# A change to a kernel

A Trainium2 kernel in Tile for eight cores. Each change is traced through the code before it is run; then its result is given, and at the end why.

## The inputs

From the reference program:

~~~python
kernel_name = 'mk_macaron_d1_jaxref_r8_c6a4de'
~~~

The reference program's inputs, by name, type and shape, before any split over the cores:

~~~text
L0_attn_x: bfloat16 [8, 1024, 128]
L0_attn_Wq: bfloat16 [128, 128]
L0_attn_Wk: bfloat16 [128, 128]
L0_attn_Wv: bfloat16 [128, 128]
L0_attn_Wo: bfloat16 [128, 128]
L0_attn_bo: bfloat16 [128]
L0_ffn_Wg: bfloat16 [8, 128, 512]
L0_ffn_Wu: bfloat16 [8, 128, 512]
L0_ffn_Wd: bfloat16 [8, 512, 128]
~~~

## The kernel

This version passes the check below. Lines that stand in the diff are not repeated here, as marked.

~~~python
import concourse.bass as bass
from concourse import mybir
BF = mybir.dt.bfloat16
F32 = mybir.dt.float32
ACTF = mybir.ActivationFunctionType
OP = mybir.AluOpType
# ... lines 7 to 16 stand in the diff
        self.ins, self.out = ins, outs[0]
    def run(self):
# ... lines 19 to 264 stand in the diff
~~~

## The check

Each version is built for the chip and then run in the instruction-level simulator with its race detector on. The run must end, and the outputs must be finite and agree with the reference within bounds. A version can fail by a data race, a semaphore race, a deadlock, NaN or inf, wrong values, a read of memory that it has not written, or a refusal by the build. The simulator fills memory that was never written with NaN and refuses most reads of bytes that still belong to an earlier tile. Tile gives a tile its slot at its first write; tiles of one tag take their slots in the order in which the code first writes them, while other ready work may be reordered; a deadlock over slots is found when the kernel is built.

## Change 1, to the kernel above

~~~diff
--- before.py
+++ after.py
@@ -7,10 +7,102 @@
 AX = mybir.AxisListType
 GROUPS = [list(range(8))]
 SHARD = ("core_a", "core_b", "hbm")
-T = 512
-NT = 4
+EPS = 1e-5
 def input_shard_spec():
     return {"L0_attn_x": (SHARD, None, None)}
+class Bank:
+    def __init__(self, idx):
+        self.idx, self.free_at = idx, 0.0
+class PT:
+    def __init__(self, cls, shape, dtype, nm):
+        self.cls, self.shape, self.dtype, self.nm = cls, shape, dtype, nm
+        self.left, self.bank, self.t, self.end = 0, None, None, 0.0
+    def __getitem__(self, k):
+        return self.t[k]
+class Op:
+    def __init__(self, alts, due, deps, alloc, uses, nm):
+        self.alts, self.due, self.alloc, self.uses, self.nm = alts, due, alloc, uses, nm
+        self.deps = [d for d in deps if d is not None]
+        self.start = self.end = self.eng = None
+        self.nleft, self.succ = 0, []
+class Sched:
+    LAT = {"PE": 0.2, "ACT": 0.152, "DVE": 0.15, "POOL": 0.1}
+    SAME = {"PE": 0.0, "ACT": 0.1, "DVE": 0.127, "POOL": 0.1}
+    def __init__(self, classes):
+        self.ops = []
+        self.classes = {c: [Bank(i) for i in idx] for c, idx in classes.items()}
+    def op(self, eng, dur, due, fn, deps=(), alloc=None, uses=(), nm="", alt=None):
+        alts = {eng: (dur, fn, 0.0)}
+        if alt:
+            alts[alt[0]] = alt[1:]
+        uses = list(uses) + ([alloc] if alloc else [])
+        o = Op(alts, due, deps, alloc, uses, nm)
+        for p in uses:
+            p.left += 1
+        self.ops.append(o)
+        return o
+    def run(self, make):
+        ops = self.ops
+        for i, o in enumerate(ops):
+            o.i = i
+            o.nleft = len(o.deps)
+            for d in o.deps:
+                d.succ.append(o)
+        free = {e: 0.0 for e in self.LAT}
+        cand = {o.i: o for o in ops if o.nleft == 0}
+        order = []
+        while cand:
+            best = None
+            for e in free:
+                opts = []
+                for o in cand.values():
+                    if e not in o.alts:
+                        continue
+                    dur, fn, pen = o.alts[e]
+                    r = pen
+                    for d in o.deps:
+                        r = max(r, d.end + pen + (self.SAME[e] if d.eng == e else self.LAT[d.eng]))
+                    bank = None
+                    if o.alloc is not None:
+                        fs = [b for b in self.classes[o.alloc.cls] if b.free_at is not None]
+                        if not fs:
+                            continue
+                        bank = min(fs, key=lambda b: b.free_at)
+                        r = max(r, bank.free_at)
+                    opts.append((r, o, bank, dur))
+                if not opts:
+                    continue
+                t = max(free[e], min(x[0] for x in opts))
+                r, o, bank, dur = min((x for x in opts if x[0] <= t + 1e-9), key=lambda x: (x[1].due, x[1].i))
+                if best is None or (t, o.due) < (best[0], best[2].due):
+                    best = (t, e, o, bank, dur)
+            assert best is not None, "stuck"
+            t, e, o, bank, dur = best
+            o.start, o.end, o.eng = t, t + dur, e
+            free[e] = o.end
+            if o.alloc is not None:
+                o.alloc.bank = bank
+                bank.free_at = None
+            for p in o.uses:
+                p.left -= 1
+                p.end = max(p.end, o.end + self.LAT[e])
+                if p.left == 0:
+                    p.bank.free_at = p.end
+            del cand[o.i]
+            order.append(o)
+            for s in o.succ:
+                s.nleft -= 1
+                if s.nleft == 0:
+                    cand[s.i] = s
+        assert len(order) == len(ops)
+        order.sort(key=lambda o: o.start)
+        self.order = order
+        for o in order:
+            if o.alloc is not None:
+                o.alloc.t = make(o.alloc)
+            fn = o.alts[o.eng][1]
+            if fn is not None:
+                fn()
 class Kernel:
     def __init__(self, tc, ins, outs):
         self.tc, self.nc = tc, tc.nc
@@ -19,246 +111,424 @@
         tc = self.tc
         with (
             tc.sbuf_pool(name="const", bufs=1) as self.const,
-            tc.sbuf_pool(name="work", bufs=2) as self.work,
-            tc.sbuf_pool(name="hid", bufs=4) as self.hid,
-            tc.sbuf_pool(name="sc", bufs=6) as self.scp,
-            tc.psum_pool(name="pg", bufs=2) as self.pg,
-            tc.psum_pool(name="pu", bufs=2) as self.pu,
-            tc.psum_pool(name="pacc", bufs=1) as self.pacc,
-            tc.psum_pool(name="pa", bufs=3) as self.pa,
+            tc.sbuf_pool(name="work", bufs=1) as self.work,
+            tc.psum_pool(name="ps", bufs=1) as self.ps,
         ):
-            self.body()
-    def body(self):
-        self.load()
-        self.constants()
-        xn1 = [None, None]
-        x1 = [None, None]
-        x2 = [None, None]
-        xn1[0] = self.layernorm(self.x[0], "A")
-        self.attn_weights()
-        acc = self.ffn(xn1[0])
-        xn1[1] = self.layernorm(self.x[1], "B")
-        x1[0] = self.residual(acc, self.x[0])
-        x2[0], xn3 = self.attention(0, x1[0])
-        acc = self.ffn(xn1[1])
-        x1[1] = self.residual(acc, self.x[1])
-        x2[1], xn3b = self.attention(1, x1[1])
-        acc = self.ffn(xn3)
-        self.finish(0, acc, x2[0])
-        acc = self.ffn(xn3b)
-        self.finish(1, acc, x2[1])
+            self.load()
+            with tc.manual_schedule():
+                self.body()
     def load(self):
-        nc, ins = self.nc, self.ins
-        x = ins["L0_attn_x"]
-        self.x = []
-        for h in range(2):
-            t = self.const.tile([128, NT, 128], BF, name=f"x{h}")
-            self.x.append(t)
-        src = x.rearrange("b (h c p) e -> (b h) p c e", h=2, c=NT, p=128)
-        nc.sync.dma_start(out=self.x[0][:], in_=src[0])
+        nc, ins, const = self.nc, self.ins, self.const
+        x = ins["L0_attn_x"].rearrange("b (c p i) e -> p (b c) i e", c=4, i=2)
+        self.x = const.tile([128, 4, 2, 128], BF, name="x")
         wg, wu, wd = ins["L0_ffn_Wg"], ins["L0_ffn_Wu"], ins["L0_ffn_Wd"]
-        self.wg = self.const.tile([128, 8, 512], BF, name="wg")
-        self.wu = self.const.tile([128, 8, 512], BF, name="wu")
-        self.wd = self.const.tile([128, 8, 4, 128], BF, name="wd")
-        self.wa = self.const.tile([128, 4, 128], BF, name="wa")
-        self.bo = self.const.tile([128, 128], F32, name="bo")
-        self.bo_b = self.const.tile([128, 128], BF, name="bo_b")
+        self.wg = const.tile([128, 8, 512], BF, name="wg")
+        self.wu = const.tile([128, 8, 512], BF, name="wu")
+        self.wd = const.tile([128, 8, 4, 128], BF, name="wd")
+        self.wa = const.tile([128, 4, 128], BF, name="wa")
+        self.bo = const.tile([128, 128], BF, name="bo")
+        nc.sync.dma_start(out=self.x[:, 0:1], in_=x[:, 0:1])
         for k, (a, b) in enumerate([(0, 1), (1, 2), (2, 4), (4, 8)]):
-            nc.scalar.dma_start(out=self.wg[:, a:b], in_=wg[a:b].rearrange("e h f -> h e f"))
+            e1 = nc.scalar if k == 0 else nc.sync
+            e1.dma_start(out=self.wg[:, a:b], in_=wg[a:b].rearrange("e h f -> h e f"))
             nc.sync.dma_start(out=self.wu[:, a:b], in_=wu[a:b].rearrange("e h f -> h e f"))
-            nc.gpsimd.dma_start(out=self.wd[:, a:b], in_=wd[a:b].rearrange("e (c f) h -> f e c h", f=128))
-            if k == 0:
-                nc.sync.dma_start(out=self.x[1][:], in_=src[1])
-                for i, nm in enumerate(["Wq", "Wk", "Wv", "Wo"]):
-                    nc.gpsimd.dma_start(out=self.wa[:, i], in_=ins["L0_attn_" + nm][:, :])
-                nc.gpsimd.dma_start(out=self.bo_b[:], in_=ins["L0_attn_bo"][:].partition_broadcast(128))
+            nc.sync.dma_start(out=self.wd[:, a:b], in_=wd[a:b].rearrange("e (f k) h -> f e k h", k=4))
+            if k == 1:
+                nc.sync.dma_start(out=self.x[:, 1:2], in_=x[:, 1:2])
+        nc.sync.dma_start(out=self.x[:, 2:4], in_=x[:, 2:4])
+        for i, nm in enumerate(["Wq", "Wk", "Wv", "Wo"]):
+            nc.sync.dma_start(out=self.wa[:, i], in_=ins["L0_attn_" + nm][:, :])
+        nc.sync.dma_start(out=self.bo[:], in_=ins["L0_attn_bo"][:].partition_broadcast(128))
     def constants(self):
         nc, const = self.nc, self.const
+        warm = const.tile([128, 512], BF, name="warm")
+        nc.vector.memset(warm[:], 0.0)
         ident = const.tile([128, 128], F32, name="ident")
         nc.vector.memset(ident[:], 1.0)
         nc.gpsimd.affine_select(out=ident[:], in_=ident[:], compare_op=OP.is_equal, fill=0.0,
                                 base=0, pattern=[[-1, 128]], channel_multiplier=1)
+        self.neghalf = const.tile([128, 4], F32, name="neghalf")
+        nc.vector.memset(self.neghalf[:], -0.5)
+        tl = const.tile([128, 4], BF, name="tl")
+        nc.scalar.activation(tl[:], self.neghalf[:], ACTF.Silu)
         self.identb = const.tile([128, 128], BF, name="identb")
         nc.vector.tensor_copy(self.identb[:], ident[:])
-        self.neghalf = const.tile([128, NT], F32, name="neghalf")
-        nc.vector.memset(self.neghalf[:], -0.5)
+        wp = self.ps.tile([128, 512], F32, tag="wp", name="wp", offset=7 * 2048)
+        for _ in range(10):
+            nc.tensor.matmul(wp[:], lhsT=warm[:, 0:128], rhs=warm[:], start=True, stop=True)
         self.qmask = const.tile([128, 4], F32, name="qmask")
-        nc.vector.tensor_reduce(out=self.qmask[:], in_=ident[:].rearrange("p (j h d) -> p h j d", j=4, h=4),
-                                axis=AX.XY, op=OP.add)
+        self.kmask = const.tile([128, 4], F32, name="kmask")
+        self.bdm = const.tile([128, 144], F32, name="bdm")
+        self.tri = const.tile([128, 4, 128], BF, name="tri")
+        self.vaug = [const.tile([128, 2, 16, 9], BF, name=f"vaug{q}") for q in range(4)]
         bd = const.tile([128, 16], F32, name="bd")
-        nc.vector.tensor_reduce(out=bd[:], in_=ident[:].rearrange("p (h d) -> p h d", d=8), axis=AX.X, op=OP.add)
-        self.bdm = const.tile([128, 16, 9], F32, name="bdm")
-        nc.vector.tensor_copy(self.bdm[:], bd[:].unsqueeze(2).broadcast_to([128, 16, 9]))
-        self.vaug = []
-        for h in range(2):
-            v = const.tile([128, NT, 16, 9], BF, name=f"vaug{h}")
-            nc.gpsimd.memset(v[:], 1.0)
-            self.vaug.append(v)
-        self.S = None
+        def masks():
+            nc.vector.tensor_reduce(out=self.qmask[:], in_=ident[:].rearrange("p (j h d) -> p h j d", j=4, h=4),
+                                    axis=AX.XY, op=OP.add)
+            nc.vector.tensor_reduce(out=self.kmask[:], in_=ident[:].rearrange("p (j r) -> p j r", j=4),
+                                    axis=AX.X, op=OP.add)
+        def blocks():
+            nc.vector.tensor_reduce(out=bd[:], in_=ident[:].rearrange("p (h d) -> p h d", d=8), axis=AX.X, op=OP.add)
+            nc.vector.tensor_copy(self.bdm[:].rearrange("p (h n) -> p h n", n=9),
+                                  bd[:].unsqueeze(2).broadcast_to([128, 16, 9]))
+        def pool():
+            nc.gpsimd.memset(self.tri[:], 1.0)
+            nc.gpsimd.affine_select(out=self.tri[:], in_=self.tri[:], compare_op=OP.is_ge, fill=0.0, base=0,
+                                    pattern=[[0, 4], [1, 128]], channel_multiplier=-1)
+            for v in self.vaug:
+                nc.gpsimd.memset(v[:], 1.0)
+        S = self.S
+        S.op("DVE", 0.41, 10.0, masks, nm="masks")
+        S.op("DVE", 0.35, 12.0, blocks, nm="blocks")
+        S.op("POOL", 2.2, 8.0, pool, nm="poolconst")
+    def layernorm(self, x, dst, due, deps, nm, natural=False, fast=False):
+        nc, work, S = self.nc, self.work, self.S
+        st = work.tile([128, 2, 6], F32, name="st" + nm)
+        mv = work.tile([128, 2, 2], F32, name="mv" + nm)
+        rs = work.tile([128, 2], F32, name="rs" + nm)
+        xn = work.tile([128, 2, 128], BF, name="xn" + nm)
+        ps = PT("a", [128, 2, 128], BF, "lnps")
+        def stats():
+            for i in range(2):
+                nc.vector.bn_stats(out=st[:, i], in_=x[:, i])
+            for i in range(2):
+                nc.vector.bn_aggr(out=mv[:, i], in_=st[:, i])
+        def rstd():
+            nc.gpsimd.tensor_scalar_add(rs[:], mv[:, :, 1], EPS)
+            nc.gpsimd.tensor_tensor(out=rs[:], in0=rs[:], in1=self.neghalf[:, 0:2], op=OP.pow)
+        def norm(eng):
+            def go():
+                for i in range(2):
+                    eng.tensor_scalar(out=xn[:, i], in0=x[:, i], scalar1=mv[:, i, 0:1], scalar2=rs[:, i:i + 1],
+                                      op0=OP.subtract, op1=OP.mult)
+            return go
+        def tr():
+            for i in range(2):
+                nc.tensor.transpose(ps[:, i], xn[:, i], self.identb[:])
+        def evac():
+            if natural:
+                nc.scalar.copy(dst.rearrange("e (p i) -> e i p", i=2), ps[:])
+            elif fast:
+                nc.vector.tensor_copy(dst, ps[:].rearrange("e i p -> e (i p)"))
+            else:
+                nc.scalar.copy(dst, ps[:].rearrange("e i p -> e (i p)"))
+        a = S.op("DVE", 0.72, due, stats, deps, nm="stats" + nm)
+        b = S.op("POOL", 0.95, due, rstd, [a], nm="rstd" + nm)
+        c = S.op("DVE", 0.5, due, norm(nc.vector), [b], nm="xn" + nm,
+                 alt=None if fast else ("POOL", 0.55, norm(nc.gpsimd), 0.3))
+        d = S.op("PE", 0.14, due, tr, [c], alloc=ps, nm="tr" + nm)
+        return S.op("DVE" if fast else "ACT", 0.264, due, evac, [d], uses=[ps], nm="xnT" + nm)
+    STEP = 0.92
+    LAG = 6
+    HB = 20
+    SB = 7
+    def T(self, s):
+        return s * self.STEP
+    def ffn_blocks(self, blocks):
+        nc, S, work = self.nc, self.S, self.work
+        self.h = {}
+        self.sl = {}
+        mults, downs = [], []
+        n = 0
+        for b, (T, rhs, rdeps, done) in enumerate(blocks):
+            m = 512 // T
+            nt = T // 128
+            steps = 32 // m
+            acc = PT("acc", [128, nt, 128], F32, "acc")
+            first_due, last_due = self.T(n), self.T(n + steps)
+            dlist = []
+            for s in range(steps):
+                g = PT("f", [128, m, T], F32, "g")
+                u = PT("f", [128, m, T], F32, "u")
+                due = self.T(n)
+                def mm(w, p, s=s, m=m, rhs=rhs):
+                    for t in range(m):
+                        j = s * m + t
+                        lhsT = w[:, j // 4].rearrange("p (f k) -> p k f", k=4)[:, j % 4]
+                        nc.tensor.matmul(p[:, t], lhsT=lhsT, rhs=rhs, start=True, stop=True)
+                def silu(n=n, g=g, m=m, T=T):
+                    self.sl[n] = work.tile([128, m, T], BF, tag=f"s{n % self.SB}", name="s")
+                    nc.scalar.activation(self.sl[n][:], g[:], ACTF.Silu)
+                def mult(n=n, u=u, m=m, T=T):
+                    self.h[n] = work.tile([128, m, T], BF, tag=f"h{n % self.HB}", name="h")
+                    nc.vector.tensor_tensor(out=self.h[n][:], in0=u[:], in1=self.sl[n][:], op=OP.mult)
+                def down(n=n, s=s, m=m, nt=nt, acc=acc):
+                    for t in range(m):
+                        j = s * m + t
+                        for c in range(nt):
+                            nc.tensor.matmul(acc[:, c], lhsT=self.h[n][:, t, c * 128:(c + 1) * 128],
+                                             rhs=self.wd[:, j // 4, j % 4], start=(j == 0 and c == 0),
+                                             stop=(j == 31), skip_group_check=True)
+                rd = rdeps if s == 0 else []
+                og = S.op("PE", 0.263, due, lambda mm=mm, g=g: mm(self.wg, g), rd, alloc=g, nm=f"G{n}")
+                ou = S.op("PE", 0.263, due, lambda mm=mm, u=u: mm(self.wu, u), rd, alloc=u, nm=f"U{n}")
+                os = S.op("ACT", 0.478, due, silu, [og, mults[n - self.SB] if n >= self.SB else None], uses=[g],
+                          nm=f"silu{n}")
+                om = S.op("DVE", 0.602, due, mult, [ou, os, downs[n - self.HB] if n >= self.HB else None], uses=[u],
+                          nm=f"mult{n}")
+                dd = min(self.T(n + self.LAG), last_due + 2 * self.STEP)
+                od = S.op("PE", 0.264, dd, down, [om, dlist[-1] if dlist else None], alloc=acc if s == 0 else None,
+                          uses=[] if s == 0 else [acc], nm=f"D{n}")
+                mults.append(om)
+                downs.append(od)
+                dlist.append(od)
+                n += 1
+            done(acc, od)
     def attn_weights(self):
-        nc = self.nc
-        ps = self.pa.tile([128, 4, 128], BF, tag="a", name="wT_ps")
+        nc, S = self.nc, self.S
+        ps = PT("a", [128, 4, 128], BF, "wtps")
+        self.waT = self.const.tile([128, 4, 128], BF, name="waT")
+        def tr():
+            for i in range(4):
+                nc.tensor.transpose(ps[:, i], self.wa[:, i], self.identb[:])
+        a = S.op("PE", 0.27, self.T(10), tr, [self.t_start], alloc=ps, nm="wT")
+        return S.op("ACT", 0.478, self.T(10), lambda: nc.scalar.copy(self.waT[:], ps[:]), [a], uses=[ps], nm="waT")
+    def attn_in(self, q, acc, last, due):
+        nc, work, S = self.nc, self.work, self.S
+        x1 = work.tile([128, 2, 128], F32, name=f"x1_{q}")
+        x1b = work.tile([128, 2, 128], F32, name=f"x1b_{q}")
+        xnT = work.tile([128, 256], BF, name=f"xnT2_{q}")
+        a = S.op("DVE", 0.335, due, lambda: nc.vector.scalar_tensor_tensor(
+            out=x1[:], in0=acc[:], scalar=0.5, in1=self.x[:, q], op0=OP.mult, op1=OP.add),
+            [last], uses=[acc], nm=f"x1_{q}")
+        ln = self.layernorm(x1, xnT[:], due, [a], f"2_{q}", natural=True)
+        b = S.op("POOL", 0.56, due + 12.0, lambda: nc.gpsimd.tensor_tensor(
+            out=x1b[:], in0=x1[:], in1=self.bo[:].unsqueeze(1).broadcast_to([128, 2, 128]), op=OP.add),
+            [a], nm=f"x1b_{q}")
+        return x1b, b, xnT, ln
+    def attn_exp(self, qs, ctx, due, wdep):
+        nc, work, S = self.nc, self.work, self.S
+        e, ps, deps = {}, {}, []
+        for q in qs:
+            x1b, b, xnT, ln = ctx[q]
+            kq = PT("a", [128, 2, 256], F32, f"kq")
+            def proj(kq=kq, xnT=xnT):
+                for i, w in ((0, 1), (1, 0)):
+                    nc.tensor.matmul(kq[:, i], lhsT=self.waT[:, w], rhs=xnT[:], start=True, stop=True)
+            deps.append(S.op("PE", 0.263, due, proj, [ln, wdep], alloc=kq, nm=f"kq{q}"))
+            e[q] = work.tile([128, 2, 256], BF, name=f"e{q}")
+            ps[q] = kq
+        def ex():
+            for q in qs:
+                nc.scalar.activation(e[q][:], ps[q][:], ACTF.Exp)
+        o = S.op("ACT", 0.956 + 2 * 1.283, due, ex, deps, uses=list(ps.values()), nm=f"exp{qs}")
+        res = {}
+        for q in qs:
+            m = work.tile([128, 2, 256], BF, name=f"m{q}")
+            phi = work.tile([128, 2, 256], BF, name=f"phi{q}")
+            def f(q=q, m=m, phi=phi):
+                nc.vector.tensor_scalar_min(m[:], e[q][:], 1.0)
+                nc.vector.scalar_tensor_tensor(out=phi[:], in0=ps[q][:], scalar=0.0, in1=m[:], op0=OP.max, op1=OP.add)
+            res[q] = (phi, S.op("DVE", 0.93, due + 0.5, f, [o], uses=[ps[q]], nm=f"phi{q}"))
+        return res
+    def attn_core(self, q, ctx, phi, ophi, state, due0, due1, x2, xnT3):
+        nc, work, S = self.nc, self.work, self.S
+        x1b, ob, xnT, ln = ctx[q]
+        D = lambda f: due0 + (due1 - due0) * f
+        vaug = self.vaug[q]
+        vp = PT("a", [128, 2, 128], F32, "vp")
+        def vproj():
+            for c in range(2):
+                nc.tensor.matmul(vp[:, c], lhsT=xnT[:, c * 128:(c + 1) * 128], rhs=self.waT[:, 2],
+                                 start=(c == 0), stop=True, skip_group_check=True)
+        ov = S.op("PE", 0.132, D(0), vproj, [ln, self.o_waT], alloc=vp, nm=f"v{q}")
+        ova = S.op("ACT", 0.3, D(0), lambda: nc.scalar.copy(
+            vaug[:].rearrange("p c h n -> p (c h) n")[:, :, 0:8], vp[:].rearrange("p c (h d) -> p (c h) d", d=8)),
+            [ov], uses=[vp], nm=f"va{q}")
+        kx = work.tile([128, 4, 256], BF, name=f"kx{q}")
+        qx = work.tile([128, 4, 256], BF, name=f"qx{q}")
+        okx, oqx = [], []
         for i in range(4):
-            nc.tensor.transpose(ps[:, i], self.wa[:, i], self.identb[:])
-        self.waT = self.const.tile([128, 4, 128], BF, name="waT")
-        nc.vector.tensor_copy(self.waT[:], ps[:])
-    def layernorm(self, x, nm):
-        nc, work = self.nc, self.work
-        st = work.tile([128, NT, 6], F32, tag="st", name="st")
-        mv = work.tile([128, NT, 2], F32, tag="mv", name="mv")
-        for c in range(NT):
-            nc.vector.bn_stats(out=st[:, c], in_=x[:, c])
-            nc.vector.bn_aggr(out=mv[:, c], in_=st[:, c])
-        rs = work.tile([128, NT], F32, tag="rs", name="rs")
-        nc.gpsimd.tensor_scalar_add(rs[:], mv[:, :, 1], 1e-5)
-        nc.gpsimd.tensor_tensor(out=rs[:], in0=rs[:], in1=self.neghalf[:], op=OP.pow)
-        xn = work.tile([128, NT, 128], BF, tag="xn", name="xn")
-        ps = self.pa.tile([128, NT, 128], BF, tag="a", name="xnT_ps")
-        for c in range(NT):
-            nc.vector.tensor_scalar(out=xn[:, c], in0=x[:, c], scalar1=mv[:, c, 0:1], scalar2=rs[:, c:c + 1],
-                                    op0=OP.subtract, op1=OP.mult)
-            nc.tensor.transpose(ps[:, c], xn[:, c], self.identb[:])
-        xnT = work.tile([128, T], BF, tag="xnT", name="xnT", bufs=4)
-        nc.scalar.copy(xnT[:], ps[:].rearrange("p c e -> p (c e)"))
-        return xnT
-    def ffn(self, xnT):
-        nc = self.nc
-        acc = self.pacc.tile([128, NT, 128], F32, tag="acc", name="acc")
-        for j in range(32):
-            e, k = j // 4, j % 4
-            g = self.pg.tile([128, T], F32, tag="g", name="g")
-            u = self.pu.tile([128, T], F32, tag="u", name="u")
-            nc.tensor.matmul(g[:], lhsT=self.wg[:, e, k * 128:(k + 1) * 128], rhs=xnT[:], start=True, stop=True)
-            nc.tensor.matmul(u[:], lhsT=self.wu[:, e, k * 128:(k + 1) * 128], rhs=xnT[:], start=True, stop=True)
-            s = self.hid.tile([128, T], BF, tag="s", name="s")
-            nc.scalar.activation(s[:], g[:], ACTF.Silu)
-            h = self.hid.tile([128, T], BF, tag="h", name="h")
-            nc.vector.tensor_tensor(out=h[:], in0=u[:], in1=s[:], op=OP.mult)
-            for c in range(NT):
-                nc.tensor.matmul(acc[:, c], lhsT=h[:, c * 128:(c + 1) * 128], rhs=self.wd[:, e, k],
-                                 start=(j == 0 and c == 0), stop=(j == 31), skip_group_check=True)
-        return acc
-    def residual(self, acc, x):
-        x1 = self.work.tile([128, NT, 128], F32, tag="x1", name="x1")
-        self.nc.vector.scalar_tensor_tensor(out=x1[:], in0=acc[:], scalar=0.5, in1=x[:], op0=OP.mult, op1=OP.add)
-        return x1
-    def phi(self, ps, nm):
-        nc, work = self.nc, self.work
-        e = work.tile([128, T], BF, tag="e" + nm, name="e" + nm)
-        nc.scalar.activation(e[:], ps[:], ACTF.Exp)
-        m = work.tile([128, T], BF, tag="m" + nm, name="m" + nm)
-        nc.vector.tensor_scalar_min(m[:], e[:], 1.0)
-        p = work.tile([128, T], BF, tag="phi" + nm, name="phi" + nm)
-        nc.vector.scalar_tensor_tensor(out=p[:], in0=ps[:], scalar=0.0, in1=m[:], op0=OP.max, op1=OP.add)
-        return p
-    def attention(self, hf, x1):
-        nc, work, pa = self.nc, self.work, self.pa
-        xnT = self.layernorm(x1, "a")
-        x1b = work.tile([128, NT, 128], F32, tag="x1b", name="x1b")
-        nc.gpsimd.tensor_tensor(out=x1b[:], in0=x1[:], in1=self.bo_b[:].unsqueeze(1).broadcast_to([128, NT, 128]),
-                                op=OP.add)
-        qp = pa.tile([128, T], F32, tag="a", name="qp")
-        nc.tensor.matmul(qp[:], lhsT=self.waT[:, 0], rhs=xnT[:], start=True, stop=True)
-        kp = pa.tile([128, T], F32, tag="a", name="kp")
-        nc.tensor.matmul(kp[:], lhsT=self.waT[:, 1], rhs=xnT[:], start=True, stop=True)
-        vp = pa.tile([128, NT, 128], F32, tag="a", name="vp")
-        for c in range(NT):
-            nc.tensor.matmul(vp[:, c], lhsT=xnT[:, c * 128:(c + 1) * 128], rhs=self.waT[:, 2],
-                             start=(c == 0), stop=True, skip_group_check=True)
-        vaug = self.vaug[hf]
-        phik = self.phi(kp, "k")
-        phiq = self.phi(qp, "q")
-        nc.scalar.copy(vaug[:].rearrange("p c h n -> p (c h) n")[:, :, 0:8],
-                       vp[:].rearrange("p c (h d) -> p (c h) d", d=8))
-        ktp = pa.tile([128, NT, 128], BF, tag="a", name="ktp")
-        for c in range(NT):
-            nc.tensor.transpose(ktp[:, c], phik[:, c * 128:(c + 1) * 128], self.identb[:])
-        kt = work.tile([128, NT, 128], BF, tag="kt", name="kt")
-        nc.scalar.copy(kt[:], ktp[:])
-        qx = work.tile([128, 4, T], BF, tag="qx", name="qx")
-        for i in range(4):
-            nc.gpsimd.tensor_scalar(out=qx[:, i], in0=phiq[:], scalar1=self.qmask[:, i:i + 1], scalar2=1.0,
-                                    op0=OP.mult, op1=OP.mult)
-        yT = work.tile([128, T], BF, tag="yT", name="yT")
-        for pr in range(NT // 2):
-            kv = pa.tile([128, 2, 16, 9], F32, tag="a", name="kv")
-            for i in range(2):
-                c = pr * 2 + i
-                nc.tensor.matmul(kv[:, i].rearrange("p h n -> p (h n)"), lhsT=kt[:, c],
-                                 rhs=vaug[:, c].rearrange("p h n -> p (h n)"),
-                                 start=(i == 0), stop=True, skip_group_check=True)
-            kvm = work.tile([128, 2, 16, 9], F32, tag="kvm", name="kvm")
-            nc.vector.tensor_tensor(
-                out=kvm[:].rearrange("p i h n -> p i (h n)"), in0=kv[:].rearrange("p i h n -> p i (h n)"),
-                in1=self.bdm[:].rearrange("p h n -> p (h n)").unsqueeze(1).broadcast_to([128, 2, 144]), op=OP.mult)
-            sbf = [None, None]
-            for i in range(2):
-                if self.S is not None:
-                    sb = work.tile([128, 144], BF, tag="sbf", name="sbf", bufs=4)
-                    nc.gpsimd.tensor_copy(sb[:], self.S[:])
-                    sbf[i] = sb
-                Sn = work.tile([128, 144], F32, tag="S", name="S", bufs=4)
-                kvi = kvm[:, i].rearrange("p h n -> p (h n)")
-                if self.S is None:
-                    nc.gpsimd.tensor_copy(Sn[:], kvi)
-                else:
-                    nc.gpsimd.tensor_tensor(out=Sn[:], in0=self.S[:], in1=kvi, op=OP.add)
-                self.S = Sn
-            A = []
-            for i in range(2):
-                c = pr * 2 + i
-                Ac = self.scp.tile([128, 4, 4, 128], BF, tag="A", name="A", bufs=3)
-                for j in range(4):
-                    sp = pa.tile([128, 4, 128], F32, tag="a", name="sp")
-                    nc.tensor.matmul(sp[:], lhsT=phik[32 * j:32 * j + 32, c * 128:(c + 1) * 128],
-                                     rhs=qx[32 * j:32 * j + 32, :, c * 128:(c + 1) * 128], start=True, stop=True)
-                    nc.scalar.copy(Ac[:, j], sp[:])
-                    nc.gpsimd.affine_select(out=Ac[:, j], in_=Ac[:, j], compare_op=OP.is_ge, fill=0.0, base=0,
-                                            pattern=[[0, 4], [1, 128]], channel_multiplier=-1)
-                A.append(Ac)
-            num = pa.tile([128, 2, 16, 9], F32, tag="a", name="num")
-            first = True
-            for i in range(2):
-                c = pr * 2 + i
-                if sbf[i] is not None:
-                    nc.tensor.matmul(num[:, i].rearrange("p h n -> p (h n)"), lhsT=phiq[:, c * 128:(c + 1) * 128],
-                                     rhs=sbf[i][:], start=first, stop=False, skip_group_check=True)
+            for dst, src, mask, lst in ((qx, 1, self.qmask, oqx), (kx, 0, self.kmask, okx)):
+                def spread(eng, dst=dst, src=src, mask=mask, i=i):
+                    return lambda: eng.tensor_scalar(out=dst[:, i], in0=phi[:, src], scalar1=mask[:, i:i + 1],
+                                                     scalar2=1.0, op0=OP.mult, op1=OP.mult)
+                lst.append(S.op("POOL", 0.36, D(0) + (0.3 * i if lst is okx else 0), spread(nc.gpsimd), [ophi],
+                                nm=f"x{q}{i}", alt=("DVE", 0.16, spread(nc.vector), 0.1)))
+        ktp = PT("a", [128, 2, 128], BF, "ktp")
+        kt = work.tile([128, 2, 128], BF, name=f"kt{q}")
+        def trk():
+            for c in range(2):
+                nc.tensor.transpose(ktp[:, c], phi[:, 0, c * 128:(c + 1) * 128], self.identb[:])
+        o1 = S.op("PE", 0.14, D(0.1), trk, [ophi], alloc=ktp, nm=f"ktp{q}")
+        o2 = S.op("ACT", 0.264, D(0.15), lambda: nc.scalar.copy(kt[:], ktp[:]), [o1], uses=[ktp], nm=f"kt{q}")
+        kv = PT("a", [128, 2, 144], F32, "kv")
+        km = work.tile([128, 2, 144], F32, name=f"km{q}")
+        def kvmm():
+            for c in range(2):
+                nc.tensor.matmul(kv[:, c], lhsT=kt[:, c], rhs=vaug[:, c].rearrange("p h n -> p (h n)"),
+                                 start=(c == 0), stop=True, skip_group_check=True)
+        o3 = S.op("PE", 0.16, D(0.2), kvmm, [o2, ova], alloc=kv, nm=f"kv{q}")
+        o4 = S.op("DVE", 0.369, D(0.25), lambda: nc.vector.tensor_tensor(
+            out=km[:], in0=kv[:], in1=self.bdm[:].unsqueeze(1).broadcast_to([128, 2, 144]), op=OP.mult),
+            [o3], uses=[kv], nm=f"km{q}")
+        sbf, osb = [], []
+        for c in range(2):
+            if state["S"] is None:
+                state["S"], state["op"] = km[:, c], o4
+                sbf.append(None)
+                osb.append(None)
+                continue
+            sb = work.tile([128, 144], BF, name=f"sb{q}{c}")
+            Sn = work.tile([128, 144], F32, name=f"S{q}{c}")
+            def cvt(sb=sb, S0=state["S"]):
+                nc.gpsimd.tensor_copy(sb[:], S0)
+            def add(Sn=Sn, S0=state["S"], k=km[:, c]):
+                nc.gpsimd.tensor_tensor(out=Sn[:], in0=S0, in1=k, op=OP.add)
+            osb.append(S.op("POOL", 0.243, D(0.3), cvt, [state["op"]], nm=f"sb{q}{c}"))
+            sbf.append(sb)
+            if not (q == 3 and c == 1):
+                state["op"] = S.op("POOL", 0.443, D(0.3), add, [state["op"], o4], nm=f"S{q}{c}")
+                state["S"] = Sn[:]
+        A, oA = [], []
+        for c in range(2):
+            At = work.tile([128, 4, 4, 128], BF, name=f"A{q}{c}")
+            A.append(At)
+            oc = []
+            for j in range(4):
+                sp = PT("a", [128, 4, 128], F32, "sp")
+                dj = D(0.1 + 0.65 * (c * 4 + j) / 8)
+                o = S.op("PE", 0.263, dj, lambda sp=sp, c=c, j=j: nc.tensor.matmul(
+                    sp[:], lhsT=kx[:, j, c * 128:(c + 1) * 128], rhs=qx[:, :, c * 128:(c + 1) * 128],
+                    start=True, stop=True), oqx + [okx[j]], alloc=sp, nm=f"sc{q}{c}{j}")
+                flag = {}
+                def ev_act(sp=sp, At=At, j=j):
+                    nc.scalar.copy(At[:, j], sp[:])
+                def ev_dve(sp=sp, At=At, j=j, flag=flag):
+                    flag["dve"] = True
+                    nc.vector.tensor_tensor(out=At[:, j], in0=sp[:], in1=self.tri[:], op=OP.mult)
+                def msk(At=At, j=j, flag=flag):
+                    if not flag:
+                        nc.gpsimd.affine_select(out=At[:, j], in_=At[:, j], compare_op=OP.is_ge, fill=0.0, base=0,
+                                                pattern=[[0, 4], [1, 128]], channel_multiplier=-1)
+                o = S.op("ACT", 0.478, dj, ev_act, [o], uses=[sp], nm=f"ev{q}{c}{j}")
+                oc.append(S.op("POOL", 0.579, dj, msk, [o], nm=f"mk{q}{c}{j}"))
+            oA.append(oc)
+        num = PT("a", [128, 2, 16, 9], F32, "num")
+        onum = []
+        for c in range(2):
+            def av(c=c):
+                first = c == 0
+                if sbf[c] is not None:
+                    nc.tensor.matmul(num[:, c].rearrange("p h n -> p (h n)"),
+                                     lhsT=phi[:, 1, c * 128:(c + 1) * 128], rhs=sbf[c][:], start=first, stop=False,
+                                     skip_group_check=True)
                     first = False
                 for h in range(16):
-                    nc.tensor.matmul(num[:, i, h], lhsT=A[i][:, h // 4, h % 4], rhs=vaug[:, c, h],
+                    nc.tensor.matmul(num[:, c, h], lhsT=A[c][:, h // 4, h % 4], rhs=vaug[:, c, h],
                                      start=first, stop=True, skip_group_check=True)
                     first = False
-            den = work.tile([128, 32], F32, tag="den", name="den")
-            numf = num[:].rearrange("p i h n -> p (i h) n")
-            nc.vector.tensor_scalar_add(den[:].unsqueeze(2), numf[:, :, 8:9], 1e-5)
+            deps = oA[c] + [osb[c], ova] + (oA[1] if c == 0 else [onum[0]])
+            onum.append(S.op("PE", 0.48, D(0.8), av, deps, alloc=num if c == 0 else None,
+                             uses=[] if c == 0 else [num], nm=f"av{q}{c}"))
+        y = work.tile([128, 2, 128], BF, name=f"y{q}")
+        den = work.tile([128, 32], F32, name=f"den{q}")
+        def div():
+            nf = num[:].rearrange("p i h n -> p (i h) n")
+            nc.vector.tensor_scalar_add(den[:].unsqueeze(2), nf[:, :, 8:9], EPS)
             nc.vector.reciprocal(den[:], den[:])
-            y = work.tile([128, 2, 128], BF, tag="y", name="y")
-            nc.vector.tensor_tensor(out=y[:].rearrange("p i (h d) -> p (i h) d", d=8), in0=numf[:, :, 0:8],
+            nc.vector.tensor_tensor(out=y[:].rearrange("p i (h d) -> p (i h) d", d=8), in0=nf[:, :, 0:8],
                                     in1=den[:].unsqueeze(2).broadcast_to([128, 32, 8]), op=OP.mult)
-            yp = pa.tile([128, 2, 128], BF, tag="a", name="yp")
-            for i in range(2):
-                nc.tensor.transpose(yp[:, i], y[:, i], self.identb[:])
-            nc.scalar.copy(yT[:, pr * 256:(pr + 1) * 256], yp[:].rearrange("p i t -> p (i t)"))
-        op = pa.tile([128, NT, 128], F32, tag="a", name="op")
-        for c in range(NT):
-            nc.tensor.matmul(op[:, c], lhsT=yT[:, c * 128:(c + 1) * 128], rhs=self.waT[:, 3],
-                             start=(c == 0), stop=True, skip_group_check=True)
-        x2 = work.tile([128, NT, 128], F32, tag="x2", name="x2")
-        nc.vector.tensor_tensor(out=x2[:], in0=op[:], in1=x1b[:], op=OP.add)
-        return x2, self.layernorm(x2, "f")
-    def finish(self, hf, acc, x2):
+        oy = S.op("DVE", 0.95, D(0.85), div, onum, uses=[num], nm=f"y{q}")
+        yp = PT("a", [128, 2, 128], BF, "yp")
+        yT = work.tile([128, 256], BF, name=f"yT{q}")
+        def try_():
+            for k in range(2):
+                nc.tensor.transpose(yp[:, k], y[:, k], self.identb[:])
+        o = S.op("PE", 0.14, D(0.9), try_, [oy], alloc=yp, nm=f"yp{q}")
+        o = S.op("ACT", 0.264, D(0.9), lambda: nc.scalar.copy(yT[:], yp[:].rearrange("p i t -> p (i t)")), [o],
+                 uses=[yp], nm=f"yT{q}")
+        op = PT("a", [128, 2, 128], F32, "op")
+        def oproj():
+            yv = yT[:].rearrange("e (p k) -> e k p", k=2)
+            for k in range(2):
+                nc.tensor.matmul(op[:, k], lhsT=yv[:, k], rhs=self.waT[:, 3], start=(k == 0), stop=True,
+                                 skip_group_check=True)
+        o = S.op("PE", 0.14, D(0.95), oproj, [o], alloc=op, nm=f"op{q}")
+        o = S.op("DVE", 0.335, D(0.95), lambda: nc.vector.tensor_tensor(
+            out=x2, in0=op[:], in1=x1b[:], op=OP.add), [o, ob], uses=[op], nm=f"x2_{q}")
+        return self.layernorm(x2, xnT3, D(1), [o], f"3_{q}")
+    def finish(self, o, nm, dma):
+        tc = self.tc
+        n = o.free_size()
+        every = self.const.tile([128, 8, n], BF, name="every" + nm)
+        def go():
+            with tc.collective(replica_groups=GROUPS, shared_outs=[every[:]], sems=1) as cc:
+                (recv,) = cc.sems
+                inc = cc.remote_dma_broadcast_einops(every[:], o[:], remote_sem=recv, repeat="R p f -> S p R f")
+                cc.wait_inc(recv, inc, acquire=[every[:]])
+            dma(every)
+        return go
+    def body(self):
         nc, tc = self.nc, self.tc
-        o = self.work.tile([128, NT, 128], BF, tag="o", name="o")
-        nc.vector.scalar_tensor_tensor(out=o[:], in0=acc[:], scalar=0.5, in1=x2[:], op0=OP.mult, op1=OP.add)
-        every = self.const.tile([128, 8, NT * 128], BF, name=f"every{hf}")
-        with tc.collective(replica_groups=GROUPS, shared_outs=[every[:]], sems=1) as cc:
-            (recv,) = cc.sems
-            inc = cc.remote_dma_broadcast_einops(every[:], o[:].rearrange("p c e -> p (c e)"), remote_sem=recv,
-                                                 repeat="R p f -> S p R f")
-            cc.wait_inc(recv, inc, acquire=[every[:]])
-        dst = self.out.rearrange("r (h c p) e -> h r p c e", h=2, c=NT, p=128)
-        for r in range(8):
-            eng = nc.sync if r % 2 == 0 else nc.scalar
-            eng.dma_start(out=dst[hf, r], in_=every[:, r].rearrange("p (c e) -> p c e", c=NT))
+        const, work = self.const, self.work
+        S = self.S = Sched({"f": [0, 1, 2, 3], "acc": [4], "a": [5, 6, 7]})
+        self.constants()
+        xnT1 = [const.tile([128, 256], BF, name=f"xnT1_{q}") for q in range(4)]
+        xnT3 = [const.tile([128, 256], BF, name=f"xnT3_{q}") for q in range(4)]
+        x2 = [const.tile([128, 2, 128], F32, name=f"x2_{q}") for q in range(4)]
+        l1 = []
+        for q in range(4):
+            l1.append(self.layernorm(self.x[:, q], xnT1[q][:], -10.0 if q == 0 else self.T(16 * q - 10),
+                                     [] if q == 0 else [self.t_start], f"1_{q}", fast=q == 0))
+            if q == 0:
+                self.t_start = l1[0]
+        self.o_waT = self.attn_weights()
+        ctx, phis, l3, state = {}, {}, {}, {"S": None, "op": None}
+        T = self.T
+        win = {0: (35, 54), 1: (45, 72), 2: (69, 88), 3: (79, 104)}
+        oa = work.tile([128, 512], BF, name="oa")
+        fin_dep = []
+        ov = self.out.rearrange("r (c p i) e -> c p r i e", c=4, i=2)
+        def dma_a(every):
+            for a in range(2):
+                nc.sync.dma_start(out=ov[a].rearrange("p r i e -> p r (i e)"), in_=every[:, :, a * 256:(a + 1) * 256])
+        def residual(acc, last, o, x2v, nm):
+            n = x2v.free_size()
+            return S.op("DVE", 0.07 + n / 960, T(0), lambda: nc.vector.scalar_tensor_tensor(
+                out=o, in0=acc[:].rearrange("p c e -> p (c e)"), scalar=0.5, in1=x2v, op0=OP.mult, op1=OP.add),
+                [last], uses=[acc], nm="fin" + nm)
+        def done1(q):
+            def go(acc, last):
+                ctx[q] = self.attn_in(q, acc, last, T(16 * q + 17))
+                if q % 2:
+                    phis.update(self.attn_exp([q - 1, q], ctx, T(16 * q + 20), self.o_waT))
+                    for k in (q - 1, q):
+                        l3[k] = self.attn_core(k, ctx, *phis[k], state, T(win[k][0]), T(win[k][1]), x2[k][:],
+                                               xnT3[k][:])
+            return go
+        def done3(q):
+            def go(acc, last):
+                x2v = x2[q][:].rearrange("p i e -> p (i e)")
+                fin_dep.append(residual(acc, last, oa[:, q * 256:(q + 1) * 256] if q < 2 else ob[:], x2v, f"f{q}"))
+                if q == 1:
+                    S.op("POOL", 4.0, T(112), self.finish(oa, "a", dma_a), fin_dep[:2] + [l3[3]], nm="colA")
+                elif q == 2:
+                    S.op("POOL", 4.0, T(113), self.finish(ob, "b", lambda every: nc.sync.dma_start(
+                        out=ov[2].rearrange("p r i e -> p r (i e)"), in_=every[:])), fin_dep[2:], nm="colB")
+            return go
+        def done4(i):
+            def go(acc, last):
+                o = work.tile([128, 128], BF, name=f"oc{i}")
+                r = residual(acc, last, o[:], x2[3][:, i], f"g{i}")
+                S.op("POOL", 4.0, T(200 + i), self.finish(o, f"c{i}", lambda every: nc.sync.dma_start(
+                    out=ov[3, :, :, i], in_=every[:])), [r], nm=f"colC{i}")
+            return go
+        ob = work.tile([128, 256], BF, name="ob")
+        class Later:
+            pass
+        blocks = [(256, xnT1[q][:], [l1[q]], done1(q)) for q in range(4)]
+        l3deps = [[], [], [], []]
+        blocks += [(256, xnT3[q][:], l3deps[q], done3(q)) for q in range(3)]
+        blocks += [(128, xnT3[3][:, i * 128:(i + 1) * 128], l3deps[3], done4(i)) for i in range(2)]
+        orig = blocks[3][3]
+        def done_last(acc, last):
+            orig(acc, last)
+            for q in range(4):
+                l3deps[q].append(l3[q])
+        blocks[3] = blocks[3][:3] + (done_last,)
+        self.ffn_blocks(blocks)
+        S.run(lambda p: self.ps.tile(p.shape, p.dtype, tag=f"{p.nm}_{p.bank.idx}", name=p.nm,
+                                     offset=p.bank.idx * 2048))
 def kernel(tc, ins, outs):
     Kernel(tc, ins, outs).run()
~~~

### Trace

1. The hunks, in order.
   - Header: `T` and `NT` go. `EPS`, `Bank`, `PT`, `Op` and `Sched` arrive, a build-time list scheduler that picks emission order and PSUM banks.
   - `run`: work and PSUM pools become `bufs=1`, and the body runs under `tc.manual_schedule()`.
   - `load`: one `x` tile `[128,4,2,128]`, new `wd` row split, most DMAs on sync, `bo` in bf16.
   - `constants`: `warm`, `wp` in bank 7, `kmask`, `tri`, four `vaug` tiles.
   - `layernorm`, `ffn_blocks`, `attn_*`: work on quarters of 256 tokens, tags `s0..s6` and `h0..h19`, banks f 0-3, acc 4, a 5-7.
   - `finish`, `body`: four collectives instead of two.

2. Token order. `"b (c p i) e -> p (b c) i e"` puts token 256c+2p+i at `[p,c,i]`. Layernorm 1 writes columns i*128+p. `down` takes `c*128:(c+1)*128` into `acc[:, c]`, so acc is again `[p,i]` and agrees with `self.x[:, q]`. Layernorm 2 has `natural=True` and writes `"e (p i) -> e i p"`, so column 2p+i holds the token in causal order. After attention, `yT[:].rearrange("e (p k) -> e k p", k=2)` selects tokens 2p+k, so `op[:, k]` is `[p,k]` and may be added to `x1b`. The output view `"r (c p i) e -> c p r i e"` inverts the load, and `ov[3, :, :, i]` receives `x2[3][:, i]`. Orders agree.

3. Hidden order. `wd` is split `(f k)`, so hidden unit 4f+k sits at partition f, slot k. The up weights use `"p (f k) -> p k f"` at index k, which gives output partition f the same unit 4f+k. The sum over j = 0..31 covers 8 experts by 4 slots. This closes.

4. Heads. `qmask[p,i]` is 1 where (p//8)%4 = i, and `kmask[p,j]` is 1 where p//32 = j. A score contracts all 128 rows of `kx[:, j]` against `qx[:, i]`, leaving head 4j+i only. `A[c][:, h // 4, h % 4]` reads that index. `kq` holds k in slot 0 and q in slot 1; `qx` uses src 1 and `kx` src 0. The output `sp` is 4*128*4 = 2048 bytes, one bank.

5. Are masks and constants emitted before readers, since the spreads list only `ophi`? `masks`, `blocks` and `poolconst` have no deps. POOL starts `poolconst` at 0.0 because nothing else is ready there. DVE runs `stats1_0` (due -10) to 0.72, then `masks` and `blocks` while rstd is pending. All start within the first microseconds of the model, and phi comes after a complete FFN block, so `order.sort(key=lambda o: o.start)` places them first. `vaug` ones precede the `va` copies in the same way.

6. Does emission order respect every listed dependency? An op enters `cand` only when `nleft == 0`, and its r is at least `d.end` plus a latency; durations are positive, so starts strictly follow. `l3deps` is the risk: the lists are empty when `blocks` is built. `done(acc, od)` of block 3 calls `done_last`, which appends `l3[q]` before block 4 evaluates `rd = rdeps if s == 0`. `done1(1)` filled l3[0], l3[1] and `done1(3)` filled l3[2], l3[3]. Steps with s>0 have no rd: could G of step 1 be emitted before xnT3 is written? The dependency is absent from `og` for s=1.

7. Following that: `rd = rdeps if s == 0 else []`, so `G1` of block 0 has no deps and enters `cand` at time 0. PE chooses by earliest readiness r, and due only among ops ready at that time. At model time 0 PE has nothing ready except ops with empty deps: G and U for every s>0 of all nine blocks, and the four f banks are free. G1 has due 0.92 and r=0, while G0 waits for l1[0]. So PE takes G1 at t=0, then U1, G2, U2 into the four f banks.

8. Does any other line hold G1 back? `o.nleft = len(o.deps)` is 0 for it; `o.alloc` is class "f" with four banks at `free_at` 0.0; `if not opts: continue` does not exclude it. Due is no release time. G1's closure runs `nc.tensor.matmul(p[:, t], lhsT=lhsT, rhs=rhs, ...)` with rhs = `xnT1[0][:]`, whose only writer is `evac` of layernorm 1_0, on DVE after rstd and transpose. The writer starts after 0.72 of stats, POOL after 2.2, the norm and the transpose, thus beyond 3. G1 starts at 0.0.

9. Emission is by start, so G1's matmul is traced before the write of `xnT1_0`. The tile is a `const.tile` with no earlier write: `constants()` does not touch it and `layernorm(...)` only registers ops. A read traced before any write has no producer to wait for; the Trainium skill does not describe such a read, but the check names it as a fault. Tile gives a slot at first write, so this tile has no bytes yet when G1 reads it.

10. Might the model stall first on an assertion? With f banks filled by G1, U1, G2, U2, silu1 and mult1 free them; later steps go on. D1 depends on `dlist[-1]` = D0, so D0 waits for mult0, which needs G0. h has 20 slots: `downs[n - self.HB]` blocks mult20 until D0. G0 has due 0 and competes for banks once l1[0] ends at about 4-5; banks recycle at roughly one step per 0.6-0.9, so about six or seven steps have passed by then, under 20. G0 wins by lowest due. No stuck assertion follows in block 0. In block 4 to 8 the early steps have high due and are reached only when PE idles.

11. The remaining places. `num` opens with one start and c=1 overwrites where bits are clear, as the PSUM page of the Trainium skill states. Two starts in `g` clear bits only, not data. SBUF sums to roughly 181 KiB, well below 208. The scan state skips only the unused last add. Collectives are emitted on POOL in one order on all cores. These close.

12. Forecast. The first fault is the FFN matmul of step 1 emitted at model time 0, before `xnT1_0` has any writer, since `rdeps` guards only s == 0. It is certain on this deterministic order and precedes everything else. The likely form is a read of a never-written tile, with NaN the neighbouring outcome if the build accepts the tile without a slot.

Verdict before the run: it reads memory that it has not written, or goes out of bounds (chance of passing: 14 in 100).

### Result

The version read memory that it had not written, or went out of bounds.

~~~text
concourse.bass_interp.WorkerFailure: Worker process crashed during simulation: 1 (exit code 1), 2 (exit code 1), 3 (exit code 1), 4 (exit code 1), 5 (exit code 1), 6 (exit code 1), 7 (exit code 1), 8 (exit code 1)
Worker 1 raised RuntimeError: Attempt to read data for sbuf tensor xnT1_0_162 (id: 26) accessed memory that's uninitialized
(The other workers' errors are in this exception's `raised`, and on stderr.)
~~~

## Trying a fix

Step 7 of the trace found this: `xnT1_0_162` is the `xnT1[0]` tile that `G1` reads at model time 0, without a dependency on its layernorm. Every step needs `rdeps`, in all nine blocks, so the repair belongs in the shared `rd` line.

~~~diff
--- before.py
+++ after.py
@@ -260,5 +260,5 @@
                                              rhs=self.wd[:, j // 4, j % 4], start=(j == 0 and c == 0),
                                              stop=(j == 31), skip_group_check=True)
-                rd = rdeps if s == 0 else []
+                rd = rdeps
                 og = S.op("PE", 0.263, due, lambda mm=mm, g=g: mm(self.wg, g), rd, alloc=g, nm=f"G{n}")
                 ou = S.op("PE", 0.263, due, lambda mm=mm, u=u: mm(self.wu, u), rd, alloc=u, nm=f"U{n}")
~~~

Each G and U now starts after its block's layernorm copy, so the emission by start puts the write first. `l3deps` is filled before block 4 is built. Within a block due times order the steps, which keeps the bank and `SB`/`HB` rings moving. The risk is a later block becoming ready before an earlier one, giving "stuck", or a fault in attention or the four collectives that the early crash hid. Chance of passing: 80 in 100.

The patched version passed the check.

The run confirms the one-line cure: with `rd = rdeps` in all nine blocks the check passes; the patched version was not run on a chip. It adds no more order than needed, since every G and U reads the `rhs` that its block's layernorm writes. The overlap it gives up was never legal. Neither "stuck" nor a hidden attention or collective fault appeared. The readers of `qmask`, `kmask`, `bdm` and `vaug` still have no dependency on `masks`, `blocks` or `poolconst`; those writes come first only by the model's start times, as step 5 works out.

## Why change 1 failed

The rule that decides the case is in `Sched`: apart from a free engine and a free PSUM bank, an op is held back only by its own `deps`; `due` is a priority, and following an earlier step of the same block adds nothing. Before the change, `layernorm` wrote `xnT` in the code above the `ffn` matmuls, so Tile saw the write first. On a chip PE would likewise multiply leftover SBUF bytes (not run).

The trace in hindsight. The forecast was right, and for the right cause. Step 7 decided it, by asking which PE ops have empty deps at time 0; step 8 closed it by finding no other line that holds `G1` back. Step 10's claim that no "stuck" assertion comes first weighed the 20 `h` slots but not the 7 `s` slots of `mults[n - self.SB]`; the result settles the doubt, since the failing version reached simulation. Step 12 left open whether the build accepts such a tile; the message shows that it did and that the read failed at run time, so the "no bytes yet" of step 9 can hold at most while the program is built. The patched version's pass bears out that no second fault stood behind this one in the check.

To carry over. When a change puts a hand-written scheduler in charge of emission order, check that every op reading a tile is emitted after that tile's writer, by a path of dependencies or, as in step 5, by start times worked out from the model; a priority such as `due` only ranks ops that are ready, and a dependency on the first step of a block alone does not by itself hold back a later op whose own `deps` do not lead back to it.
